# A change to a kernel

A Trainium2 kernel in raw Bass. Each change is traced through the code before it is run; then its result is given, and at the end why.

## The inputs

From the reference program:

~~~python
kernel_name = 'mk_decoder_preln_d1_seqx_r8_14d6cb'
~~~

The reference program's inputs, by name, type and shape:

~~~text
x: float32 [8, 128, 256]
ctx_2048: float32 [8, 128, 256]
L0_attn_W_dq: float32 [256, 128]
L0_attn_W_uq: float32 [128, 224]
L0_attn_W_qr: float32 [128, 32]
L0_attn_W_dkv: float32 [256, 170]
L0_attn_W_ukv: float32 [170, 480]
L0_attn_W_kr: float32 [256, 32]
L0_attn_W_o: float32 [256, 256]
L0_attn_q_ln_w: float32 [128]
L0_attn_q_ln_b: float32 [128]
L0_attn_kv_ln_w: float32 [170]
L0_attn_kv_ln_b: float32 [170]
L0_xattn_Wh: float32 [2, 128, 128]
L0_xattn_wg_w: float32 [256, 256]
L0_xattn_wo_w: float32 [256, 256]
L0_xattn_gn_gamma: float32 [256]
L0_xattn_gn_beta: float32 [256]
L0_ffn_gate_w: float32 [16, 256]
L0_ffn_w_gate_up: float32 [16, 256, 352]
L0_ffn_w_down: float32 [16, 176, 256]
L0_ffn_shared_gate_up: float32 [256, 704]
L0_ffn_shared_down: float32 [352, 256]
~~~

## The kernel

This version passes the check below. Parts that the changes do not touch are left out, as marked.

~~~python
import math
import numpy as np
import concourse.bass as bass
from concourse import mybir
from contextlib import ExitStack
T = 128
B = 8
D = 256
KD = D // 128
H, DH = 16, 16
HN = 14
NOPE = HN * DH
# ... lines 13 to 23 left out
I = 176
# ... lines 25 to 28 left out
HT = T // 2
MORE = 2 * ((SLOTS - 1) // HT // 2 + 1)
BLOCKS = E + (MORE - E) // 2
HALVES = 2 * BLOCKS
THRESHOLDS = B * T // HT - 1
# ... lines 34 to 37 left out
RB = 4
SB = 4
PR = 4
PAIRS = B // 2
# ... lines 42 to 44 left out
R_THR, R_LOW, R_BLK, R_SLOT, R_TOK, R_DUMMY = (int(v) for v in np.cumsum([0, THRESHOLDS, E * E, HALVES, HT, 2 * B]))
R_RING, R_MORE, R_BASE, R_N = (int(v) for v in R_DUMMY + np.cumsum([BLOCKS, 2 * RB, MORE, E]))
# ... lines 47 to 66 left out
def routing_constants():
# ... lines 68 to 73 left out
    c[:, R_BLK:R_BLK + HALVES] = lower + upper
# ... lines 75 to 77 left out
    c[:, R_TOK:R_TOK + B] = T * np.arange(B)
    c[:, R_TOK + B:R_TOK + 2 * B] = p + 1
    c[:, R_RING:R_RING + RB] = E + 1 + 2 * (RB - 1 - np.arange(RB))
    c[:, R_RING + RB:R_RING + 2 * RB] = 2 * E + 2 * (RB - 1 - np.arange(RB))
# ... lines 82 to 88 left out
def decoder_layer(nc, x, x_t, ctx_in, table, table_b, table_r, w_m, w_q, w_kv, w_out, wh, wh_t, wg, wo, gn,
# ... lines 90 to 93 left out
    with ctx:
# ... lines 95 to 103 left out
        tabr = wm_s[:].rearrange("p k n -> p (k n)")[:, 0:R_N]
# ... lines 105 to 134 left out
        qx_s = sb("qx_s", [128, B, 4, T])
# ... lines 136 to 191 left out
        dve_block_hot, act_block_numbers, pool_block_numbers = sem("dve_block_hot"), sem("act_block_numbers"), sem("pool_block_numbers")
# ... lines 193 to 199 left out
        chain = sem("chain")
# ... lines 201 to 217 left out
        (dve_logits, act_router_exp, dve_top2, pe_counts, dve_block_experts) = [sem(n) for n in (
            "dve_logits act_router_exp dve_top2 pe_counts dve_block_experts").split()]
        dve_slot_hot, pe_slot_table, dve_rows, dma_ffn_in = [sem(n) for n in "dve_slot_hot pe_slot_table dve_rows dma_ffn_in".split()]
        act_shared_silu, dve_shared_hidden, pe_shared_down, dve_shared_added = [sem(n) for n in (
            "act_shared_silu dve_shared_hidden pe_shared_down dve_shared_added").split()]
        dma_gathered = [sem(f"dma_gathered{i}") for i in range(RB)]
        dma_scattered = [sem(f"dma_scattered{i}") for i in range(RB)]
# ... lines 225 to 255 left out
        ffn_bank = lambda q: bank[4 if q < PAIRS - 1 else 2]
# ... lines 257 to 274 left out
        ring_i = sb("ring_i", [1, RB], i32)
        bei = sb("bei", [1, MORE], i32)
        shared_bank = lambda q, c: bank[((6, 7, 1) if q < PAIRS - 1 else (5, 7, 6))[c]]
# ... lines 278 to 285 left out
        by = sb("by", [128, RB, D])
        qxr = [qx_s[:].rearrange("p b k t -> p (b k t)"), 0]
        hot = carve(qxr, B * HT).bitcast(bf16).rearrange("p (n t) -> p n t", n=2 * B)
        num = carve(qxr, 2 * B * HALVES).rearrange("p (n b) -> p n b", n=2 * B)
        num_b = carve(qxr, 2 * B * HALVES).bitcast(bf16).rearrange("p (f n b) -> p f n b", f=2, n=2 * B)
        bx = carve(qxr, RB * D).rearrange("p (r n) -> p r n", r=RB)
# ... lines 292 to 303 left out
        def _(sp):
# ... lines 305 to 333 left out
            sp.dma_start(tabr, table_r).then_inc(ld_table_r, 16)
# ... lines 335 to 341 left out
            for q in range(PAIRS):
# ... lines 343 to 345 left out
            sp.wait_ge(dve_block_experts, 1)
# ... lines 347 to 352 left out
                sp.dma_start(dn_x[:, j % SB], w_dn[bass.ds(e, 1), :, :, :].rearrange("e p k n -> p (e k) n")).then_inc(dma_staged[j % SB], 16)
            sp.wait_ge(dve_ring, 1)
            written = [sp.value_load(ring_i[0:1, r:r + 1], min_val=16, max_val=16 * len(range(r, BLOCKS, RB))) for r in range(RB)]
            for r in range(RB):
                sp.wait_ge(dma_scattered[r], written[r])
            for t in range(B):
                sp.dma_start(yg[t],
                             expert_out[0:SLOTS, :].rearrange("(k b p) d -> b p k d", k=2, b=B)[t]).then_inc(dma_token_outputs[t], 16)
            for t in range(B - 2):
                sp.wait_ge(dve_second_sum, t + 1)
                sp.dma_start(out[t, :, :], x_s[:, t, :]).then_inc(dma_out, 16)
            sp.wait_ge(dve_shared_added, PAIRS)
            sp.dma_start(out[B - 2, :, :], x_s[:, B - 2, :]).then_inc(dma_out, 16)
            for r in range(RB):
                sp.wait_ge(dma_scattered[r], 16 * len(range(r, BLOCKS, RB)))
            sp.wait_ge(dma_out, 16 * B)
        @block.gpsimd
        def _(pool):
            nc.gpsimd.memset(halfpow[:], -0.5).then_inc(set_pool, 1)
            nc.gpsimd.memset(v_s[:], 0.0).then_inc(set_pool, 1)
            pool.wait_ge(set_pool, 2)
            def rsqrt(kind, b, ready, done):
                pool.wait_ge(ready, b + 1)
                nc.gpsimd.tensor_tensor(rs[:, kind, b % 2, :], ve[:, kind, b % 2, :], halfpow[:, 0:1],
                                        ALU.pow).then_inc(done, 1)
            def rsqrt_latent(b):
                pool.wait_ge(dve_latents_var, b + 1)
                nc.gpsimd.tensor_tensor(rs2[:, b % 2, :], ve2[:, b % 2, :], halfpow[:, 0:2], ALU.pow).then_inc(pool_latents_rstd, 1)
            def rsqrt_x(n, lo, hi):
                pool.wait_ge(dve_x_var, n)
                nc.gpsimd.tensor_tensor(rsx[:, lo:hi], vex[:, lo:hi], halfpow[:, lo:hi], ALU.pow).then_inc(pool_x_rstd, 1)
            def spread_rden(b):
                pool.wait_ge(dve_rden, b + 1)
                if b == 0:
                    pool.wait_ge(pe_ctx_keys, 2 * XH)
                if b >= 1:
                    pool.wait_ge(pe_rden_T, b)
                nc.gpsimd.tensor_copy(rdx.rearrange("p (h d) -> p h d", h=H),
                                      rden[:, b % 2, :].unsqueeze(2).to_broadcast([128, H, DH])).then_inc(pool_rden_spread, 1)
            tiles = lambda b: 0 <= b < B
            rsqrt_x(1, 0, 1)
            rsqrt_latent(0)
            rsqrt_x(2, 1, 2)
            rsqrt_latent(1)
            rsqrt_x(3, 2, 4)
            for i in range(B):
                if tiles(i - 1):
                    spread_rden(i - 1)
                if tiles(i + 2):
                    rsqrt_latent(i + 2)
                if i == 0:
                    rsqrt_x(4, 4, B)
                if i == B - 1:
                    spread_rden(i)
                if tiles(i - 1):
                    rsqrt(LX1, i - 1, dve_x1_var, pool_x1_rstd)
            rsqrt(LX1, B - 1, dve_x1_var, pool_x1_rstd)
            def rsqrt_pair(kind, q, ready, done):
                pool.wait_ge(ready, q + 1)
                nc.gpsimd.tensor_tensor(rsp[:, kind, q % 2, :], vep[:, kind, q % 2, :], halfpow[:, 0:2], ALU.pow).then_inc(done, 1)
            def gate_mix(q):
                pool.wait_ge(dve_gates, q + 1) if q < PAIRS - 1 else pool.wait_ge(act_last_gates, 1)
                pool.wait_ge(act_mix_T, q + 1)
                if q >= 2:
                    pool.wait_ge(pe_cross_out, q - 1)
                nc.gpsimd.tensor_tensor(zT[q % 2][:], qx_s[:, 2 * q:2 * q + 2, 0:KD, :].rearrange("p b k t -> p k b t"),
                                        yT[q % 2][:], ALU.mult).then_inc(pool_gated, 1)
            rsqrt_pair(MIX, 0, dve_mix_var, pool_mix_rstd)
            rsqrt_pair(MIX, 1, dve_mix_var, pool_mix_rstd)
            gate_mix(0)
            rsqrt_pair(MIX, 2, dve_mix_var, pool_mix_rstd)
            rsqrt_pair(MIX, 3, dve_mix_var, pool_mix_rstd)
            gate_mix(1)
            gate_mix(2)
            rsqrt_pair(FFN, 0, dve_x2_var, pool_x2_rstd)
            gate_mix(3)
            rsqrt_pair(FFN, 1, dve_x2_var, pool_x2_rstd)
            rsqrt_pair(FFN, 2, dve_x2_var, pool_x2_rstd)
# ... lines 431 to 440 stand in the diff
            for i in range(BLOCKS + LAG):
                if i < BLOCKS:
                    if i >= RB:
                        pool.wait_ge(pe_block_T, i - RB + 1)
                    pool.indirect_dma_start(bx[:, i % RB, :], None, ffn_in[:],
                                            bass.IndirectOffsetOnAxis(ap=idx[:, 0, i:i + 1], axis=0)).then_inc(dma_gathered[i % RB], 16)
                k = i - LAG
                if k >= 0:
                    pool.wait_ge(act_expert_out, k + 1)
                    pool.indirect_dma_start(expert_out[:], bass.IndirectOffsetOnAxis(ap=idx[:, 1, k:k + 1], axis=0),
                                            by[:, k % RB, :], None).then_inc(dma_scattered[k % RB], 16)
        @block.tensor
        def _(pe):
            mm, tr = nc.tensor.matmul, nc.tensor.transpose
            def front_project(b):
                pe.wait_ge(ld_x_t[0 if b < 2 else 1], 16)
                if b >= 2:
                    pe.wait_ge(dve_queries, b)
                for k in range(KD):
                    if b == 0:
                        pe.wait_ge(dve_centred, k + 1)
                    last = mm(latent_bank(b)[:, 0:MW], xTr[:, k, b, :], wm_s[:, k, :], start=k == 0, stop=k == KD - 1)
                last.then_inc(pe_latents, 1)
            def weight_mean():
                pe.wait_ge(set_mean, 1)
                pe.wait_ge(ld_w_m, 16)
                for k in range(KD):
                    last = mm(bank[2][:, 0:MW], mean_w[:], wm_s[:, k, :], start=k == 0, stop=k == KD - 1)
                last.then_inc(pe_w_mean, 1)
            def latent_transpose(b):
                pe.wait_ge(dve_latents_normed, b + 1)
                tr(latent_bank(b)[:, 0:T], lat[:, b % 2, 0:QP], idf)
                for k in range(2):
                    last = tr(latent_bank(b)[0:KPH, (k + 1) * T:(k + 2) * T],
                              lat[:, b % 2, QP + k * KPH:QP + (k + 1) * KPH], idf)
                last.then_inc(pe_latents_T, 1)
            def keys_values(b):
                if b == 1:
                    pe.wait_ge(act_keys_values, 1)
                if b >= 2:
                    pe.wait_ge(act_probs_T, NC * (b - 1) - 1)
                for k in range(2):
                    last = mm(bank[3][:, 0:NOPE + D], ckvT[:, b % 2, k, :], wkv_s[:, k, :], start=k == 0, stop=k == 1)
                last.then_inc(pe_keys_values, 1)
            def queries(b):
                pe.wait_ge(act_latents, b + 1)
                mm(latent_bank(b)[:, 0:QW], cqT[:, b % 2, :], wq_s[:], start=True, stop=True).then_inc(pe_queries, 1)
            def qk_transpose(b):
                pe.wait_ge(dve_queries, b + 1)
                pe.wait_ge(act_keys_values, b + 1)
                for k in range(4):
                    last = tr(qk_bank(b)[:, k * T:(k + 1) * T], qk[:, b % 2, k * 128:(k + 1) * 128], idf)
                last.then_inc(pe_qk_T, 1)
            def masks(b):
                if b:
                    pe.wait_ge(act_exp, NC * b)
                for r in range(NC):
                    rows = slice(32 * r, 32 * r + 32)
                    for j in range(4):
                        mm(score_bank(r)[32 * j:32 * j + 32, :].rearrange("p (h k) -> p h k", h=CH), idb[rows, rows],
                           maskq[rows, j:j + 1, :].to_broadcast([32, CH, T]), start=True, stop=False, skip_group_check=True)
            def scores(b):
                pe.wait_ge(dve_qk_T, b + 1)
                for g in range(2):
                    for r in range(NC):
                        rows = slice(32 * r, 32 * r + 32)
                        last = mm(score_bank(r)[:, g * 2 * T:(g + 1) * 2 * T].rearrange("p (h k) -> p h k", h=2),
                                  qkT[rows, b % 2, g, :], kbd[rows, b % 2, g, :, :], start=False, stop=g == 1,
                                  skip_group_check=True)
                last.then_inc(pe_scores, 1)
            def prob_transpose(n):
                i, c = n // NC, n % NC
                pe.wait_ge(act_exp, n + 1)
                if c == 2:
                    pe.wait_ge(dve_qk_T, i + 2) if i < B - 1 else pe.wait_ge(act_x1_T, B - 2)
                elif 0 < n < NC * B - 1:
                    pe.wait_ge(act_probs_T, n - 1 if c == 3 else n)
# ... lines 518 to 659 left out
                    gates(2, 1)
                    cross_scores(0)
                if tiles(i + 2):
                    latent_transpose(i + 2)
                if i == 0:
                    ctx_keys(1, 1)
                prob_transpose(n + 2)
                if tiles(i - 2) and i < B - 1:
                    cross_transpose(i - 2)
            cross_scores(1)
            prob_transpose(NC * B - 1)
            cross_scores(2)
            weigh_values(NC * B - 4)
            weigh_values(NC * B - 3)
            weigh_values(NC * B - 2)
            rden_transpose(B - 1)
            weigh_values(NC * B - 1)
            cross_scores(3)
            out_project(B - 1)
            cross_transpose(B - 2)
            ctx_values(0, 0)
            cross_scores(4)
            cross_scores(5)
            ctx_values(0, 1)
            cross_scores(6)
            cross_transpose(B - 1)
            ctx_values(1, 0)
            cross_scores(7)
            ctx_values(1, 1)
            gates(3, 0)
            def cross_mix(q):
                pe.wait_ge(dve_decayed, 1)
                pe.wait_ge(act_ctx_values, q + 1)
                o = bank[mix_bank[q]][:].rearrange("p (b h e) -> p b h e", b=2, h=XH)
                for h in range(XH):
                    last = mm(o[:, :, h, :], aT[:, h, :], cv_s[:, 2 * q:2 * q + 2, h, :],
                              start=h == 0, stop=h == XH - 1, skip_group_check=True)
                last.then_inc(pe_mix, 1)
            def mix_transpose(q):
                pe.wait_ge(dve_mix_normed, q + 1)
                if q:
                    pe.wait_ge(act_mix_T, q)
                for b in range(2):
                    for k in range(KD):
                        last = tr(bank[2][:, (2 * k + b) * T:(2 * k + b + 1) * T],
                                  yh[q % 2][:, b, k * 128:(k + 1) * 128], idf)
                last.then_inc(pe_mix_T, 1)
            def cross_out(q):
                pe.wait_ge(pool_gated, q + 1)
                if q >= 2:
                    pe.wait_ge(dve_x2, q - 1)
                for b in range(2):
                    for k in range(KD):
                        last = mm(bank[cross_bank[q % 2]][:, b * D:(b + 1) * D], zT[q % 2][:, k, b, :], wo_s[:, k, :],
                                  start=b == 0 and k == 0, stop=b == 1 and k == KD - 1, skip_group_check=True)
                last.then_inc(pe_cross_out, 1)
            def ffn_transpose(q):
                pe.wait_ge(dve_ffn_in, q + 1)
                if q == PAIRS - 1:
                    pe.wait_ge(act_mix_T, PAIRS)
                elif q:
                    pe.wait_ge(act_ffn_in_T, q)
                for b in range(2):
                    for k in range(KD):
                        last = tr(ffn_bank(q)[:, (2 * k + b) * T:(2 * k + b + 1) * T],
                                  x1_s[:, 2 * q + b, k * 128:(k + 1) * 128], idf)
                last.then_inc(pe_ffn_in_T, 1)
            def routers():
                pe.wait_ge(act_ffn_in_T, PAIRS)
                for k in range(KD):
                    for q in range(PAIRS):
                        last = mm(bank[5][32 * q:32 * (q + 1), 0:2 * T].rearrange("p (b t) -> p b t", b=2), gate_s[:, k, :],
                                  xfT[:, k, q::PAIRS, :],
                                  start=k == 0, stop=k == KD - 1, skip_group_check=True)
                last.then_inc(pe_logits_T, 1)
            def logits_transpose():
                pe.wait_ge(act_logits_T, 1)
# ... lines 737 to 743 stand in the diff
                    pe.wait_ge(dve_logits, 1)
                elif q:
                    pe.wait_ge(dve_shared_hidden, n - SC + 1)
                for j in halves:
                    for k in range(KD):
# ... lines 749 to 754 stand in the diff
                pe.wait_ge(dve_shared_hidden, SC * (q + 1))
                if q >= 2:
                    pe.wait_ge(dve_shared_added, q - 1)
                for b in range(2):
                    for c in range(SC):
                        r = shared_rows(c)
                        last = mm(bank[shared_out(q)][:, b * D:(b + 1) * D], shT[0:r, q % 2, c, b * T:(b + 1) * T],
                                  sdn_s[0:r, c, :], start=c == 0, stop=c == SC - 1)
                last.then_inc(pe_shared_down, 1)
            def count_pairs():
                pe.wait_ge(dve_top2, 1)
                pe.wait_ge(set_ones, 1)
                rank = bank[2][:, 0:B * E]
                for t in range(B - 1):
                    mm(rank[:, (t + 1) * E:].rearrange("p (t e) -> p t e", e=E), onesb[:],
                       mb[:, t:t + 1, :].to_broadcast([128, B - 1 - t, E]), start=t == 0, stop=False,
                       skip_group_check=True)
                mm(rank, trib, mb[:].rearrange("p t e -> p (t e)"), start=False, stop=True, skip_group_check=True)
                for t in range(B):
# ... lines 774 to 780 stand in the diff
                    for t in range(B):
                        for f in range(2):
                            for u in range(2):
                                last = mm(bank[4][u * HT:(u + 1) * HT, k * BLOCKS:(k + 1) * BLOCKS], hot[:, k * B + t, :],
                                          num_b[:, f, k * B + t, u * BLOCKS:(u + 1) * BLOCKS],
                                          start=t == 0 and f == 0, stop=t == B - 1 and f == 1, skip_group_check=True)
                last.then_inc(pe_slot_table, 1)
            def block_transpose(i):
                slot = i % RB
                pe.wait_ge(dma_gathered[slot], 16 * (i // RB) + 16)
                if i >= 2:
                    pe.wait_ge(dve_block_T, i - 1)
                for k in range(KD):
                    last = tr(bank[6 + i % 2][:, k * T:(k + 1) * T], bx[:, slot, k * 128:(k + 1) * 128], idf)
                last.then_inc(pe_block_T, 1)
            def hidden_transpose(i):
                pe.wait_ge(dve_hidden, i + 1)
                if i >= 2:
                    pe.wait_ge(act_hidden_T, i - 1)
                if i == 1:
                    pe.wait_ge(dve_shared_added, PAIRS - 1)
                for k in range(2):
                    last = tr(hidden_bank(i)[0:IH, k * T:(k + 1) * T], bh[:, i % 2, k * IH:(k + 1) * IH], idf)
                last.then_inc(pe_hidden_T, 1)
            def expert_up(i):
                e = expert(i)
                pe.wait_ge(dve_block_T, i + 1)
                if i >= 2:
                    pe.wait_ge(dve_hidden, i - 1)
                if i >= E:
                    pe.wait_ge(dma_staged[(i - E) % SB], 32 * ((i - E) // SB + 1))
                for k in range(KD):
                    mm(bank[2 + i % 2][0:HT, 0:2 * I], bxT[:, i % 2, k, 0:HT], gu_s[:, k, bass.ds(e, 1), :],
                       start=k == 0, stop=k == KD - 1, skip_group_check=True)
                    last = mm(bank[2 + i % 2][HT:T, 0:2 * I], bxT[:, i % 2, k, HT:T],
                              gu_s[:, k, i, :] if i < E else gu_x[:, (i - E) % SB, k, :],
                              start=k == 0, stop=k == KD - 1, skip_group_check=True)
                last.then_inc(pe_expert_up, 1)
            def expert_down(i):
                e = expert(i)
                pe.wait_ge(act_hidden_T, i + 1)
                if i >= 2:
                    pe.wait_ge(act_expert_out, i - 1)
                if i == 1:
                    pe.wait_ge(dve_shared_hidden, SC * (PAIRS - 1) + 1)
                for k in range(2):
                    mm(bank[4 + i % 2][0:HT, 0:D], bhT[:, i % 2, k, 0:HT], dn_s[:, k, bass.ds(e, 1), :],
                       start=k == 0, stop=k == 1, skip_group_check=True)
                    last = mm(bank[4 + i % 2][HT:T, 0:D], bhT[:, i % 2, k, HT:T],
                              dn_s[:, k, i, :] if i < E else dn_x[:, (i - E) % SB, k, :],
                              start=k == 0, stop=k == 1, skip_group_check=True)
                last.then_inc(pe_expert_down, 1)
            expert_reg = [pe.alloc_register(f"expert{j}") for j in range(RB)]
            def read_expert(i):
                pe.reg_load(expert_reg[i % RB], bei[0:1, more_of(i):more_of(i) + 1])
            def expert(i):
                return pe.snap(expert_reg[i % RB], min_val=0, max_val=E - 1)
            pe.wait_ge(ld_gate, 16)
            for q in range(PAIRS):
                cross_mix(q)
            keep_busy(bank[5], 3)
            mix_transpose(0)
            keep_busy(bank[5], 4)
            mix_transpose(1)
            gates(3, 1)
            cross_out(0)
            mix_transpose(2)
            cross_out(1)
            mix_transpose(3)
            cross_out(2)
            pe.wait_ge(act_last_gates, 1)
            keep_busy(bank[5], 5)
            ffn_transpose(0)
            cross_out(3)
            ffn_transpose(1)
            pe.wait_ge(ld_shared, 48)
            shared_up(0, 0)
            shared_up(0, 1)
            ffn_transpose(2)
            ffn_transpose(3)
            shared_up(0, 2)
            routers()
            shared_up(1, 0, (0,))
            logits_transpose()
            shared_up(1, 0, (1,))
            shared_up(1, 1)
            shared_up(1, 2)
            count_pairs()
            shared_down(0)
            shared_up(2, 0)
            shared_up(2, 1)
            shared_up(2, 2)
# ... lines 873 to 885 stand in the diff
            expert_up(1)
            block_transpose(2)
            block_transpose(3)
            for i in range(2, BLOCKS):
                hidden_transpose(i - 2)
                expert_up(i)
                if i + 2 < BLOCKS:
                    block_transpose(i + 2)
                if i >= 3:
                    expert_down(i - 3)
                if i + 1 < BLOCKS:
                    read_expert(i + 1)
            hidden_transpose(BLOCKS - 2)
            expert_down(BLOCKS - 3)
            hidden_transpose(BLOCKS - 1)
            expert_down(BLOCKS - 2)
            expert_down(BLOCKS - 1)
            shared_up(PAIRS - 1, 1)
            shared_up(PAIRS - 1, 2)
            for c in range(SC):
                pe.wait_ge(dve_shared_hidden, SC * (PAIRS - 1) + c + 1)
                r = shared_rows(c)
                for b in range(2):
                    last = mm(last_pair_out(b), shT[0:r, (PAIRS - 1) % 2, c, b * T:(b + 1) * T], sdn_s[0:r, c, :],
                              start=c == 0, stop=c == SC - 1)
                    if c == SC - 1:
                        last.then_inc(pe_shared_down, 1)
        @block.scalar
        def _(act):
            copy = lambda o, i: nc.scalar.activation(o, i, ACT.Copy)
            def exps(n):
                act.wait_ge(dve_row_max, n + 1)
                if n >= 2:
                    act.wait_ge(pe_probs_T, n - 1)
                if n >= 2 * NC and n % NC == 0:
                    act.wait_ge(dve_rden, n // NC - 1)
                for h in range(CH):
                    d0 = n % NC // 2 * 8 + 2 * h + n % 2
                    last = nc.scalar.activation(pr_s[:, n % 2, h, :], score_bank(n)[:, h * T:(h + 1) * T], ACT.Exp,
                                                bias=mx[:, n % 4, h:h + 1], accum_out=den[:, n // NC % 2, d0:d0 + 1])
                last.then_inc(act_exp, 1)
            def kv_out(b):
                act.wait_ge(pe_keys_values, b + 1)
                if b >= 2:
                    act.wait_ge(pe_qk_T, b - 1)
                if b >= 3:
                    act.wait_ge(pe_weighed, NC * (b - 2))
                copy(qk[:, b % 2, D:D + NOPE], bank[3][:, 0:NOPE])
                copy(v_s[:, b % 3, :, 0:VB - DH].rearrange("p a (h e) -> p a h e", h=8)[:, :, :, 0:DH],
                     bank[3][:, NOPE:NOPE + D].rearrange("p (a h d) -> p a h d", a=2, h=8)).then_inc(act_keys_values, 1)
            def prT_out(n):
                act.wait_ge(pe_probs_T, n + 1)
                if n >= PR:
                    act.wait_ge(pe_weighed, n - PR + 1)
                copy(prT[:, n % PR, :, :].rearrange("p k t -> p (k t)"), probs_bank(n)[:]).then_inc(act_probs_T, 1)
            def x1T_out(b):
                act.wait_ge(pe_x1_T, b + 1)
                copy(qx_s[:, b, XH:XH + KD, :].rearrange("p k t -> p (k t)"),
                     x1T_out_bank(b)).then_inc(act_x1_T, 1)
            def last_gates_out():
                act.wait_ge(pe_gates, PAIRS)
                nc.scalar.activation(qx_s[:, B - 2:B, 0:KD, :], bank[4][:].rearrange("p (k b t) -> p b k t", k=KD, b=2),
                                     ACT.Relu).then_inc(act_last_gates, 1)
            def latents_out(b):
                act.wait_ge(pe_latents_T, b + 1)
                if b < 2:
                    nc.scalar.activation(cqT[:, b % 2, :], latent_bank(b)[:, 0:T], ACT.Identity, scale=lnq_s[:, 0:1], bias=lnq_s[:, 1:2])
                else:
                    act.wait_ge(dve_latents, b - 1)
                    act.wait_ge(pe_keys_values, b - 1)
                for k in range(2):
                    last = nc.scalar.activation(ckvT[:, b % 2, k, :], latent_bank(b)[0:KPH, (k + 1) * T:(k + 2) * T],
                                                ACT.Identity, scale=lnkv_s[:, k, 0:1], bias=lnkv_s[:, k, 1:2])
                last.then_inc(act_latents, 1)
            def wh_square_out():
                act.wait_ge(pe_wh_square, 1)
                copy(whm_s.rearrange("p h n -> p (h n)"), bank[7][:, 0:XH * HD]).then_inc(act_wh_square, 1)
# ... lines 963 to 1028 left out
            def block_numbers():
                act.wait_ge(dve_block_hot, 1)
                nc.scalar.activation(num_b[:, 1], num, ACT.Copy, scale=tabr[:, R_TOK + B:R_TOK + B + 1]).then_inc(act_block_numbers, 1)
# ... lines 1032 to 1065 left out
            def y_out(i):
                act.wait_ge(pe_expert_down, i + 1)
                if i >= RB:
                    act.wait_ge(dma_scattered[i % RB], 16 * (i // RB))
                copy(by[:, i % RB, :], bank[4 + i % 2][:, 0:D]).then_inc(act_expert_out, 1)
            shared_silu(PAIRS - 1, 0)
# ... lines 1072 to 1083 left out
            shared_silu(PAIRS - 1, 1)
            shared_silu(PAIRS - 1, 2)
            act.wait_ge(dve_shared_added, PAIRS + 1)
            act.dma_start(out[B - 1, :, :], x_s[:, B - 1, :]).then_inc(dma_out, 16)
        @block.vector
        def _(dve):
# ... lines 1090 to 1099 left out
            def normalize(kind, b, o, src):
                return V.tensor_scalar(o, src, ag[:, kind, b % 2, 0:1], rs[:, kind, b % 2, :], ALU.subtract, ALU.mult)
# ... lines 1102 to 1121 left out
            def qk_out(b):
# ... lines 1123 to 1126 left out
                for g in range(2):
                    last = V.tensor_tensor(kbd[:, b % 2, g, :, :],
                                           qk_bank(b)[:, (2 + g) * T:(3 + g) * T].unsqueeze(1).to_broadcast([128, 2, T]),
                                           tab[:, C_HEAD:C_HEAD + 2].unsqueeze(2).to_broadcast([128, 2, T]), ALU.mult)
                last.then_inc(dve_qk_T, 1)
            def rope(which, src, dst, done, scale=None):
# ... lines 1133 to 1135 left out
                src = src.unsqueeze(1).to_broadcast([128, 3, ROPE])
                if scale is None:
                    link(V.tensor_tensor(turns(t), src, cs, ALU.mult))
                else:
                    link(V.scalar_tensor_tensor(turns(t), src, scale, cs, ALU.mult, ALU.mult))
# ... lines 1141 to 1147 left out
            def latent_variance(b):
# ... lines 1149 to 1154 left out
                V.scalar_tensor_tensor(ve2[:, b % 2, :], vex[:, b:b + 1].to_broadcast([128, 2]), LN_EPS,
                                       ag2[:, b % 2, :, 1], ALU.mult, ALU.add).then_inc(dve_latents_var, 1)
            def latent_normalize(b):
# ... lines 1158 to 1161 left out
                for j, (lo, hi) in enumerate(((0, QP), (QP, QP + KP))):
                    V.tensor_scalar(lat[:, b % 2, lo:hi], latent_bank(b)[:, lo:hi], ag2[:, b % 2, j, 0:1],
                                    rs2[:, b % 2, j:j + 1], ALU.subtract, ALU.mult)
                dve.wait_ge(pool_x_rstd, min(b + 1, 3 + b // 4))
                rope(1, latent_bank(b)[:, QP + KP:MW], qk[:, b % 2, D + NOPE:2 * D], dve_latents_normed, rsx[:, b:b + 1])
            def query_latents_out(b):
                dve.wait_ge(pe_latents_T, b + 1)
                dve.wait_ge(pe_queries, b - 1)
                V.tensor_scalar(cqT[:, b % 2, :], latent_bank(b)[:, 0:T], lnq_s[:, 0:1], lnq_s[:, 1:2], ALU.mult,
# ... lines 1171 to 1187 left out
            def out_normalize(b):
# ... lines 1189 to 1192 left out
                V.tensor_tensor(oT[:, b % 2, :, :].rearrange("p k t -> p (k t)"), bank[6][:, 0:D], rdT, ALU.mult).then_inc(dve_attn_normed, 1)
# ... lines 1194 to 1262 left out
            link(V.tensor_tensor(atmp, bank[7][:, 0:XH * T].rearrange("p (h t) -> p h t", h=XH),
                                 tab[:, C_DECAY:C_DECAY + XH * T].rearrange("p (h t) -> p h t", h=XH), ALU.mult))
            link(V.scalar_tensor_tensor(aT, atmp, -1.0, atmp, ALU.mult, ALU.max))
# ... lines 1266 to 1272 left out
            def normalize_pair(kind, q, o, src):
                for b in range(2):
                    last = V.tensor_scalar(o[:, b, :], src[:, b, :], agp[:, kind, q % 2, b, 0:1],
                                           rsp[:, kind, q % 2, b:b + 1], ALU.subtract, ALU.mult)
# ... lines 1277 to 1299 left out
            def shared_mul(q, c):
                n, r = SC * q + c, shared_rows(c)
                dve.wait_ge(act_shared_silu, n + 1)
                if q >= 2:
                    dve.wait_ge(pe_shared_down, q - 1)
                V.tensor_tensor(shT[0:r, q % 2, c, :], shared_bank(q, c)[0:r, 2 * T:4 * T], sg[0:r, c, :],
                                ALU.mult).then_inc(dve_shared_hidden, 1)
            def shared_add(q):
                dve.wait_ge(pe_shared_down, q + 1)
                pair = x_s[:, 2 * q:2 * q + 2, :].rearrange("p b d -> p (b d)")
                V.tensor_tensor(pair, bank[shared_out(q)][:], pair, ALU.add).then_inc(dve_shared_added, 1)
            mix_variance(0)
            mix_variance(1)
            mix_normalize(0)
            mix_normalize(1)
            mix_variance(2)
            mix_variance(3)
            mix_normalize(2)
            mix_normalize(3)
            ffn_variance(0)
            ffn_variance(1)
            ffn_normalize(0)
            ffn_variance(2)
            ffn_normalize(1)
            ffn_variance(3)
            ffn_normalize(2)
            ffn_normalize(3)
            iota = tab[:, C_IOTA:C_IOTA + E].unsqueeze(1).to_broadcast([128, B, E])
            wide = lambda s: s.unsqueeze(2).to_broadcast([128, B, E])
            top_w, top_i = [s8[:, 0, :], s8[:, 1, :]], [s8[:, 2, :], s8[:, 3, :]]
            top_l = [s8[:, 4, :], s8[:, 5, :]]
            def index(k):
                link(V.scalar_tensor_tensor(t128[:, 1], t128[:, 0], float(E), iota, ALU.mult, ALU.add))
                link(V.tensor_reduce(top_i[k], t128[:, 1], op=ALU.min, axis=AX.X))
                link(V.tensor_tensor(oh[:, k], iota, wide(top_i[k]), ALU.is_equal))
            for c in range(SC):
                shared_mul(0, c)
            dve.wait_ge(pe_logits, 1)
            logits = bank[5][:, 2 * T:4 * T].rearrange("p (t e) -> p t e", t=B)[:, :, 0:E]
            link(V.reduce_max(top_l[0], logits, AX.X))
            link(V.tensor_tensor(t128[:, 0], logits, wide(top_l[0]), ALU.is_lt))
            index(0)
            link(V.scalar_tensor_tensor(rest, oh[:, 0], -3.0e38, logits, ALU.mult, ALU.add))
            link(V.reduce_max(top_l[1], rest, AX.X))
            link(V.tensor_tensor(t128[:, 0], rest, wide(top_l[1]), ALU.is_lt))
            index(1)
            V.tensor_tensor(mb[:], oh[:, 0], oh[:, 1], ALU.add).then_inc(dve_top2, 1)
            shared_mul(1, 0)
            shared_mul(1, 1)
            def router_weights():
                dve.wait_ge(act_router_exp, 1)
                link(V.reduce_sum(s8[:, 6, :], ex, AX.X))
                link(V.reciprocal(top_w[0], s8[:, 6, :]))
                link(V.tensor_tensor(top_w[1], second_exp, top_w[0], ALU.mult))
            dve.wait_ge(pe_counts, 1)
            dve.wait_ge(ld_table_r, 16)
            c = cmp[:, :, 0:THRESHOLDS]
            link(V.tensor_tensor(c, bank[2][:, B * E:(B + 1) * E].unsqueeze(2).to_broadcast([128, E, THRESHOLDS]),
                                 tabr[:, R_THR:R_THR + THRESHOLDS].unsqueeze(1).to_broadcast([128, E, THRESHOLDS]), ALU.is_gt))
            link(V.reduce_sum(nb[:, 0, :], c, AX.X))
            link(V.tensor_tensor(cmp, nb[:, 0, :].unsqueeze(1).to_broadcast([128, E, E]),
                                 tabr[:, R_LOW:R_LOW + E * E].rearrange("p (a b) -> p a b", a=E), ALU.mult))
            link(V.reduce_sum(nb[:, 1, :], cmp, AX.X))
            link(V.scalar_tensor_tensor(nb[:, 2, :], nb[:, 1, :], float(HT), tabr[:, R_BASE:R_BASE + E], ALU.mult, ALU.add))
            shared_mul(1, 2)
            rank = bank[2][:, 0:B * E].rearrange("p (t e) -> p t e", e=E)
            link(V.scalar_tensor_tensor(t128[:, 0], rank, float(HT), nb[:, 2, :].unsqueeze(1).to_broadcast([128, B, E]),
                                        ALU.is_ge, ALU.mult))
            link(V.tensor_tensor(t128[:, 1], rank, t128[:, 0], ALU.add))
            link(V.tensor_tensor(ohp, t128[:, 1:2].to_broadcast([128, 2, B, E]), oh, ALU.mult))
            link(V.reduce_sum(posf[:, 0, :], ohp.rearrange("p k t e -> p (k t) e"), AX.X))
            link(V.scalar_tensor_tensor(posf[:, 0, :], s8[:, 2:4, :].rearrange("p k t -> p (k t)"), float(HT), posf[:, 0, :],
                                        ALU.mult, ALU.add))
            link(V.tensor_copy(posi[:, 0, :], posf[:, 0, :]))
            V.tensor_single_scalar(posi[:, 1, :], posi[:, 0, :], HT - 1, op=ALU.bitwise_and)
            link(V.tensor_single_scalar(posi[:, 2, :], posi[:, 0, :], HT.bit_length() - 1, op=ALU.logical_shift_right))
            link(V.tensor_copy(posf[:, 1:3, :], posi[:, 1:3, :]))
            V.tensor_tensor(num, tabr[:, R_BLK:R_BLK + HALVES].unsqueeze(1).to_broadcast([128, 2 * B, HALVES]),
# ... lines 1378 to 1383 stand in the diff
            shared_mul(2, 1)
            dve.wait_ge(pe_slot_table, 1)
            best_n, second_n = bank[4][:, 0:BLOCKS], bank[4][:, BLOCKS:2 * BLOCKS]
            link(V.tensor_copy(ids[:, 0, :], second_n))
            link(V.tensor_tensor(ids[:, 1, :], best_n, ids[:, 0, :], ALU.add))
            link(V.tensor_scalar(ids[:, 2, :], ids[:, 0, :], 0.0, float(B * T), ALU.is_gt, ALU.mult))
            V.tensor_scalar(idx[:, 0, :], ids[:, 1, :], -1.0, 0.0, ALU.add, ALU.max)
            link(V.scalar_tensor_tensor(ids[:, 3, :], ids[:, 1, :], 0.0, tabr[:, R_DUMMY:R_DUMMY + BLOCKS],
                                        ALU.is_equal, ALU.mult))
            link(V.tensor_tensor(ids[:, 3, :], ids[:, 3, :], ids[:, 2, :], ALU.add))
            V.scalar_tensor_tensor(idx[:, 1, :], ids[:, 3, :], -1.0, ids[:, 1, :], ALU.add, ALU.add).then_inc(dve_rows, 1)
            shared_mul(2, 2)
            shared_add(0)
            link(V.tensor_tensor(bcmp, nb[0:1, 1, :].unsqueeze(1).to_broadcast([1, MORE, E]),
                                 tabr[0:1, R_MORE:R_MORE + MORE].unsqueeze(2).to_broadcast([1, MORE, E]), ALU.is_le))
            link(V.reduce_sum(be[:, 0, :], bcmp, AX.X))
            V.tensor_scalar_add(bei[:], be[:, 0, :], -1.0).then_inc(dve_block_experts, 1)
            link(V.tensor_scalar(be[:, 1, 0:RB], tabr[0:1, R_RING:R_RING + RB], nb[0:1, 0, E - 1:E], nb[0:1, 1, E - 1:E],
                                 ALU.add, ALU.add))
            link(V.tensor_tensor(be[:, 1, 0:RB], be[:, 1, 0:RB], tabr[0:1, R_RING + RB:R_RING + 2 * RB], ALU.max))
            link(V.tensor_copy(ring_i[:], be[:, 1, 0:RB]))
            link(V.tensor_single_scalar(ring_i[:], ring_i[:], RB.bit_length(), op=ALU.logical_shift_right))
            V.tensor_single_scalar(ring_i[:], ring_i[:], 4, op=ALU.logical_shift_left).then_inc(dve_ring, 1)
            def bT_out(i):
                dve.wait_ge(pe_block_T, i + 1)
                if i >= 2:
                    dve.wait_ge(pe_expert_up, i - 1)
                V.tensor_copy(bxT[:, i % 2, :, :].rearrange("p k t -> p (k t)"), bank[6 + i % 2][:, 0:D]).then_inc(dve_block_T, 1)
            def h_mul(i):
                dve.wait_ge(act_expert_silu, i + 1)
                if i >= 2:
                    dve.wait_ge(pe_hidden_T, i - 1)
                V.tensor_tensor(bh[:, i % 2, :], bank[2 + i % 2][:, I:2 * I], bs[:, i % 2, :], ALU.mult).then_inc(dve_hidden, 1)
            def weigh_pair(t):
                dve.wait_ge(dve_shared_added, min(t // 2 + 1, PAIRS - 1))
                for k in range(2):
                    for u in (t, t + 1):
                        dve.wait_ge(dve_first_sum, u + 1) if k else dve.wait_ge(dma_token_outputs[u], 16)
                        V.scalar_tensor_tensor(x_s[:, u, :], yg[u][:, k, :], top_w[k][:, u:u + 1], x_s[:, u, :],
                                               ALU.mult, ALU.add).then_inc(dve_second_sum if k else dve_first_sum, 1)
            bT_out(0)
            shared_add(1)
            bT_out(1)
            shared_mul(PAIRS - 1, 0)
            h_mul(0)
            shared_add(2)
            bT_out(2)
            h_mul(1)
            bT_out(3)
            router_weights()
            for i in range(2, BLOCKS):
                h_mul(i)
                if i + 2 < BLOCKS:
                    bT_out(i + 2)
            weigh_pair(0)
            weigh_pair(2)
            weigh_pair(4)
            shared_mul(PAIRS - 1, 1)
            weigh_pair(6)
            shared_mul(PAIRS - 1, 2)
            for b in range(2):
                t = B - 2 + b
                dve.wait_ge(pe_shared_down, PAIRS + b)
                dve.wait_ge(dve_second_sum, t + 1)
                V.tensor_tensor(x_s[:, t, :], last_pair_out(b), x_s[:, t, :], ALU.add).then_inc(dve_shared_added, 1)
def kernel(**inputs):
    import numpy as _np
    import concourse.bacc as _bacc
    from concourse import mybir as _mybir
    from concourse.bass_utils import run_bass_kernel_spmd as _run
    g = {k: _np.asarray(v) for k, v in inputs.items()}
    def by_quadrant(w):
        lead = w.shape[0]
        return w.reshape(lead, 2, 2, 2, 2, DH)
    def halves_first(w, lo=0):
        w = w.copy()
        w[:, lo:lo + ROPE] = w[:, lo:lo + ROPE].reshape(-1, 2, 2, DH // 2).transpose(0, 2, 1, 3).reshape(-1, ROPE)
        return w
# ... lines 1462 to 1498 left out
~~~

## The check

Each version is built for the chip and then run in the instruction-level simulator with its race detector on. The run must end, and the outputs must be finite and agree with the reference within bounds. A version can fail by a data race, a semaphore race, a deadlock, NaN or inf, wrong values, a read of memory that it has not written, or a refusal by the build. The simulator fills memory that was never written with NaN and refuses most reads of bytes that still belong to an earlier tile.

## Change 1, to the kernel above

~~~diff
--- before.py
+++ after.py
@@ -431,10 +431,8 @@
             rsqrt_pair(FFN, 3, dve_x2_var, pool_x2_rstd)
             pool.wait_ge(ld_table_r, 16)
             pool.wait_ge(dve_block_hot, 1)
-            for k in range(2):
-                last = nc.gpsimd.tensor_tensor(num_b[:, 0, k * B:(k + 1) * B, :], num[:, k * B:(k + 1) * B, :],
-                                               tabr[:, R_TOK:R_TOK + B].unsqueeze(2).to_broadcast([128, B, HALVES]), ALU.mult)
-            last.then_inc(pool_block_numbers, 1)
+            nc.gpsimd.tensor_tensor(num_b[:, 0, 0:B, :], num[:, 0:B, :],
+                                    tabr[:, R_TOK:R_TOK + B].unsqueeze(2).to_broadcast([128, B, HALVES]), ALU.mult).then_inc(pool_block_numbers, 1)
             LAG = RB + 4
             pool.wait_ge(dma_ffn_in, 16 * PAIRS)
             pool.wait_ge(dve_rows, 1)
@@ -737,7 +735,7 @@
                 for b in range(2):
                     last = tr(bank[5][:, (2 + b) * T:(3 + b) * T], lgT[:, b * T:(b + 1) * T], idf)
                 last.then_inc(pe_logits, 1)
-            def shared_up(q, c, halves=(0, 1)):
+            def shared_up(q, c, halves=(0, 1), between=()):
                 n, r = SC * q + c, shared_rows(c)
                 pe.wait_ge(act_ffn_in_T, q + 1)
                 if q == PAIRS - 1 and c == 0:
@@ -749,6 +747,8 @@
                         last = mm(shared_bank(q, c)[0:r, 2 * j * T:2 * (j + 1) * T],
                                   sgu_s[:, k, j * SI + c * 128:j * SI + c * 128 + r],
                                   xfT[:, k, 2 * q:2 * q + 2, :].rearrange("p b t -> p (b t)"), start=k == 0, stop=k == KD - 1)
+                        for i in between[KD * j + k:KD * j + k + 1]:
+                            read_expert(i)
                 if 1 in halves:
                     last.then_inc(pe_shared_up, 1)
             def shared_down(q):
@@ -774,7 +774,7 @@
                     last = mm(bank[2][:, B * E:(B + 1) * E], onesb[:], mb[:, t, :], start=t == 0, stop=t == B - 1)
                 last.then_inc(pe_counts, 1)
             def slot_table():
-                pe.wait_ge(dve_slot_hot, 1)
+                pe.wait_ge(dve_slot_hot, 2)
                 pe.wait_ge(pool_block_numbers, 1)
                 pe.wait_ge(act_block_numbers, 1)
                 for k in range(2):
@@ -873,13 +873,11 @@
             slot_table()
             shared_down(1)
             shared_down(2)
+            pe.wait_ge(dve_block_experts, 1)
+            shared_up(PAIRS - 1, 0, between=range(RB - 1))
             block_transpose(0)
-            pe.wait_ge(dve_block_experts, 1)
-            for i in range(RB - 1):
-                read_expert(i)
             pe.wait_ge(ld_gate_up, 16 * 8)
             pe.wait_ge(ld_down, 16 * 4)
-            shared_up(PAIRS - 1, 0)
             block_transpose(1)
             expert_up(0)
             pe.wait_ge(dve_shared_added, 2)
@@ -1378,6 +1376,9 @@
                                  posf[:, 2, :].unsqueeze(2).to_broadcast([128, 2 * B, HALVES]), ALU.is_equal).then_inc(dve_block_hot, 1)
             V.tensor_tensor(hot, tabr[:, R_SLOT:R_SLOT + HT].unsqueeze(1).to_broadcast([128, 2 * B, HT]),
                             posf[:, 1, :].unsqueeze(2).to_broadcast([128, 2 * B, HT]), ALU.is_equal).then_inc(dve_slot_hot, 1)
+            dve.wait_ge(dve_block_hot, 1)
+            V.tensor_tensor(num_b[:, 0, B:2 * B, :], num[:, B:2 * B, :],
+                            tabr[:, R_TOK:R_TOK + B].unsqueeze(2).to_broadcast([128, B, HALVES]), ALU.mult).then_inc(dve_slot_hot, 1)
             link(V.tensor_tensor(second_gap, top_l[1], top_l[0], ALU.subtract))
             V.tensor_tensor(lg, logits, wide(top_l[0]), ALU.subtract).then_inc(dve_logits, 1)
             shared_mul(2, 0)
~~~

### Trace

1. The hunks in order.
 - Pool: two multiplies into `num_b[:, 0]` (both k halves) become one over `0:B`. `pool_block_numbers` still gets one increment.
 - PE `shared_up`: a new parameter `between` and a `read_expert` loop after each matmul.
 - PE `slot_table`: the wait on `dve_slot_hot` goes from 1 to 2.
 - PE main order: the `dve_block_experts` wait and `shared_up(PAIRS - 1, 0, between=range(RB - 1))` move before `block_transpose(0)`. The plain loop of three `read_expert` calls goes. Bank 5, `bei` and `expert_reg` are touched.
 - DVE: a wait on `dve_block_hot` and a multiply into `num_b[:, 0, B:2 * B, :]`, which increments `dve_slot_hot`.

2. Pool and DVE halves. The old loop covered `k * B:(k + 1) * B` for k = 0, 1, with the same factor `R_TOK:R_TOK + B` both times. The new Pool call is k = 0. The new DVE call is k = 1, with the same factor. Shapes are [128, 8, HALVES] for output, `num` and broadcast. The union is 0:16, so every element read by `num_b[:, f, k * B + t, ...]` at f = 0 has a writer; f = 1 comes from ACT, whose `num_b[:, 1]` is unchanged. The factors are at most 7 * 128 = 896 and `num` is a 0/1 comparison result, so bf16 holds each product exactly.

3. Operand legality on DVE. Both inputs and the output are SBUF, all start at partition 0, and the op is a plain multiply. The Trainium skill's VectorE hang rule needs two SBUF inputs in different quadrants; these share one. Nothing here touches PSUM. This closes.

4. Is `num` complete when DVE reads it? The skill's VectorE page says the DRAIN does not make a same-engine read-after-write safe. The write of `num` ends in `.then_inc(dve_block_hot, 1)` and the new line before the read is `dve.wait_ge(dve_block_hot, 1)`. `tabr` was awaited earlier on this queue by `dve.wait_ge(ld_table_r, 16)`. Closed by those waits.

5. Does the DVE write hit bytes still in use? `num_b` is carved from `qx_s`, after `hot` and `num`. The line setting E is left out; THRESHOLDS = 1024 / 64 - 1 = 15, and E = 16 is assumed for a size estimate. SLOTS is the row count of a (k b p) view, 2 * 8 * 128 = 2048, so MORE = 2 * (2047 // 64 // 2 + 1) = 32, BLOCKS = 24, HALVES = 48. `hot` takes words 0..511, `num` 512..1279, `num_b` 1280..2047. The f = 0 half is 1280..1663; Pool writes 1280..1471 and DVE 1472..1663. The two are disjoint, and each is whole 4-byte words (384 bf16 = 192 words).

6. Old users of words 1472..1663: `qx_s` b = 2 at k = 3, and b = 3 at k = 0. Pool reads b = 3 at k = 0 in `gate_mix(1)`; PE may read both through the cross attention. Before this point DVE has passed `dve.wait_ge(pe_counts, 1)`. On PE, `count_pairs` follows `cross_out(1)`, which waited `pool_gated` at 2. So Pool's read is complete before `pe_counts`, and earlier PE reads are complete because matmuls complete in program order. The writers of those gates precede `pool_gated` through `dve_gates`. Even with another E, all of `gate_mix(0..3)` lies behind `pe_counts`, as `cross_out(3)` also comes before `count_pairs`. The write is ordered.

7. Can `slot_table` start early? `dve_slot_hot` gets 1 from `hot` and 1 from the new multiply, both on the DVE queue, a strict FIFO. The wait is now 2, so it needs both. `pool_block_numbers` at 1 covers the k = 0 half and `act_block_numbers` covers f = 1. No other printed increment of `dve_slot_hot` exists, so the total of 2 is only met by both. The semaphore question closes.

8. Does the new wait stall DVE or PE in a cycle? DVE waits on its own earlier instruction, which depends on nothing later. The multiply comes directly after `hot` and needs nothing from PE's `slot_table`. DVE's `pe_slot_table` wait comes after the increments. No cycle.

9. The later link calls. `link(V.tensor_tensor(second_gap, ...))` follows; the body of `link` is left out. The new multiply does not touch `chain`, like the `hot` line just above it, so a count of chained increments is not shifted by it.

10. `between` in `shared_up`. Default `()`: any slice is empty, so the other calls add nothing. For `range(3)`: j = 0, k = 0 gives [0:1] → 0; j = 0, k = 1 gives [1:2] → 1; j = 1, k = 0 gives [2:3] → 2; j = 1, k = 1 gives [3:4] → empty. Experts 0, 1, 2 are read exactly once. `last` is the matmul in every case, and no register load follows the fourth, so `last.then_inc(pe_shared_up, 1)` is attached to the final matmul. `read_expert` is defined later in the same function than `shared_up` but before any call of it.

11. Registers. `pe.wait_ge(dve_block_experts, 1)` precedes the first load, and `bei` is written by the single instruction that increments it. `expert_up(0)` snaps register 0 after its load. The loop loads register 3 at i = 2, before `expert_up(3)`, as before. Register loads are sequencer work between matmuls and change no PSUM state.

12. Bank 5 at the earlier place. `shared_bank(3, 0)` is bank 5. Its earlier content is the logits; the last printed reader is `V.tensor_tensor(lg, logits, ...).then_inc(dve_logits, 1)`, and `shared_up` waits `dve_logits` at 1 for q = 3, c = 0. Was something else supplied by the `block_transpose(0)` that used to stand ahead? It waited `dma_gathered[0]` at 16, behind Pool's `dve_rows`; `dve_rows` precedes `dve_block_experts` on DVE. The remaining waits that used to stand ahead, `ld_gate_up` and `ld_down`, cover expert weights. `sgu_s` was awaited by `pe.wait_ge(ld_shared, 48)`, and `xfT` by `act_ffn_in_T` at 4.

13. Could bank 5 be `shared_out(q)`? That line is left out. `shared_add(0)` precedes `dve_block_experts`, still awaited first. `shared_add(1)` and `shared_add(2)` come after `bT_out(0)`; `shared_add(2)` also follows `h_mul(0)`, which needs the later `expert_up(0)`. Bank 5 for q = 2 would destroy data already in the passing order. For q = 1, neither order has a wait between `shared_add(1)` and `shared_up(3, 0)`, so the move removes no ordering.

14. Bank 6 in `block_transpose(0)`: the earlier user `shared_bank(2, 0)` was read by `shared_mul(2, 0)`, and `shared_down(2)` waits `dve_shared_hidden` at 9. Its position after that is kept.

15. Does the earlier `dve_block_experts` wait deadlock? DVE before that increment needs `pe_slot_table`, silu results for pair 2 and `pe_shared_down` at 1; the PE work behind all three is issued earlier. `bT_out(0)`, which needs `pe_block_T`, comes after it. Pool gathers need `dve_rows` and no PE block for i < 4. Silu of (3, 0) becomes ready earlier, and its order on ACT is unchanged. No cycle.

16. Weighing. The riskiest new access is the DVE write into `num_b[:, 0, B:2 * B, :]` over old `qx_s` bytes, closed by `dve.wait_ge(pe_counts, 1)` behind `cross_out`, and its reader by `pe.wait_ge(dve_slot_hot, 2)`. The residue is the unseen body of `link` and the `shared_out` map. The forecast is a pass.

Verdict before the run: it passes the check (chance of passing: 91 in 100).

### Result

The version passed the check. It also gave the right result on a Trainium2 chip.

## Why change 1 passed

A near version failed with a data race:

~~~text
RaceCondition: Single-core race (core 0)
READ(qx_s) without proper synchronization with prior op WRITE(qx_s) which is DVE instruction #345, but this READ is only synchronized with DVE instructions through #344.
Prior Instruction I-4406 : DVE TensorTensor wait:S[chain]>=106 out=[dt.float32@qx_s_set+512:[[4096, 128], [1, 768]]] in=[dt.float32@wm_s_set+271:[[660, 128], [0, 16], [1, 48]], dt.float32@posf_set+32:[[48, 128], [1, 16], [0, 48]]] op=AluOpType.is_equal  update:S[dve_block_hot]++1
[cut]
~~~

From that version to this one:

~~~diff
--- before.py
+++ after.py
@@ -1377,4 +1377,5 @@
             V.tensor_tensor(hot, tabr[:, R_SLOT:R_SLOT + HT].unsqueeze(1).to_broadcast([128, 2 * B, HT]),
                             posf[:, 1, :].unsqueeze(2).to_broadcast([128, 2 * B, HT]), ALU.is_equal).then_inc(dve_slot_hot, 1)
+            dve.wait_ge(dve_block_hot, 1)
             V.tensor_tensor(num_b[:, 0, B:2 * B, :], num[:, B:2 * B, :],
                             tabr[:, R_TOK:R_TOK + B].unsqueeze(2).to_broadcast([128, B, HALVES]), ALU.mult).then_inc(dve_slot_hot, 1)
~~~

The weakest point is the new DVE multiply, which reads `num[:, B:2 * B, :]` soon after the same engine wrote `num`. Only the `hot` instruction stands between them. The line that keeps it right is `dve.wait_ge(dve_block_hot, 1)`, because the write of `num` ends in `.then_inc(dve_block_hot, 1)`.

The near version lacks only that line. Its message names the write: an `is_equal` at `qx_s_set+512`, 768 words, which updates `dve_block_hot`. It says a READ of `qx_s` is covered only through DVE #344 while the write is #345. The reader's instruction is cut; it is likely the new multiply. The deciding rule comes from the message: queue order on DVE does not cover a read of an earlier DVE write. The Trainium skill's VectorE page agrees that a same-engine read-after-write needs ordering, but it also measured one intervening DVE op as enough in its cases. Whether the near version would go wrong on a chip is not run.

The consumer is held too: `pe.wait_ge(dve_slot_hot, 2)` can be met only after both `hot` and the multiply. Pool's half is covered by `pool_block_numbers`, and both halves use the same factor. The register loads 0, 1, 2 follow `dve_block_experts`, and the last matmul keeps its increment.

The trace in hindsight. The forecast was right. Step 4 decided it: it asked whether `num` is complete and closed that on the added wait, which the near version shows to be the needed line. Step 16 ranked the write over old `qx_s` bytes as riskiest; the near run failed instead at the access that step 4 closed. Step 5 assumed E = 16; the message bears this out, with 48 halves, `num` at +512 for 768 words, and the block table at 271 = 15 + 256. Steps 6, 9 and 13 leaned on left-out lines: the readers and writers of old `qx_s`, the body of `link`, and `shared_out`. The passing run shows no checker fault there.

To carry over. When part of an elementwise step moves onto the engine that produced its input, check for a wait that covers the producing instruction, or an explicit drain, before the read, and check that the consumer's count on the semaphore the moved part increments was raised to include it.
